# A change to a kernel

A Trainium2 kernel in raw Bass. Each change is traced through the code before it is run; then its result is given, and at the end why.

## The inputs

From the reference program:

~~~python
kernel_name = 'mk_decoder_postln_d2_seqx_r8_5b4922'
~~~

The reference program's inputs, by name, type and shape:

~~~text
x: float32 [8, 128, 256]
ctx_2048: float32 [8, 128, 256]
mask_BxSxS2_ff0: float32 [8, 128, 128]
L0_attn_Wq: float32 [256, 256]
L0_attn_bq: float32 [256]
L0_attn_Wk: float32 [256, 256]
L0_attn_bk: float32 [256]
L0_attn_Wv: float32 [256, 256]
L0_attn_bv: float32 [256]
L0_attn_Wo: float32 [256, 256]
L0_attn_bo: float32 [256]
L0_attn_alibi_slopes: float32 [16]
L0_xattn_ssm_kernel: float32 [16, 256]
L0_xattn_D: float32 [16]
L0_ffn_router_w: float32 [256, 8]
L0_ffn_router_b: float32 [8]
L0_ffn_expert_w: float32 [8, 256, 256]
L0_ffn_expert_b: float32 [8, 256]
L0_ffn_out_w: float32 [256, 256]
L0_ffn_out_b: float32 [256]
L1_attn_Wq: float32 [256, 256]
L1_attn_Wk: float32 [256, 256]
L1_attn_Wv: float32 [256, 256]
L1_attn_Wo: float32 [256, 256]
L1_attn_gamma: float32 [16]
L1_attn_beta: float32 [16]
L1_xattn_wq: float32 [256, 256]
L1_xattn_bq: float32 [256]
L1_xattn_wk: float32 [256, 256]
L1_xattn_bk: float32 [256]
L1_xattn_wv: float32 [256, 256]
L1_xattn_bv: float32 [256]
L1_xattn_wo: float32 [256, 256]
L1_xattn_bo: float32 [256]
L1_ffn_w_gate: float32 [1024, 256]
L1_ffn_w_up: float32 [1024, 256]
L1_ffn_w_down: float32 [256, 1024]
~~~

## The kernel

This version passes the check below. Parts that the changes do not touch are left out, as marked.

~~~python
from contextlib import ExitStack
import concourse.bass as bass
from concourse import mybir
F32 = mybir.dt.float32
BF16 = mybir.dt.bfloat16
ALU = mybir.AluOpType
ACT = mybir.ActivationFunctionType
AX = mybir.AxisListType
B, S, D = 8, 128, 256
H, HD = 16, 16
PAD = 32
LANES, GROUPS = 4, 4
KC = D // 128
MH, MD = 16, 8
E = 8
FF = 1024
FC = FF // 128
LN_EPS = 1e-5
Q_EPS = 1e-8
ACT_EPS = 1e-5
ROUND = 1.5 * 2.0 ** 23
A, MIX, MOE, LIN, CROSS, FFN = range(6)
ATT = {A: 0, LIN: 1, CROSS: 2}
STG = {A: 0, MOE: 1, LIN: 2}
SEMAPHORES = """
# ... lines 26 to 38 left out
LOADS = "x x_rest const a a_small ctx toep moe moe_small moe_bias lin cross mask ffn0 ffn1 ffn2".split()
def loop(eng, visit, first):
    with eng.Fori(first // 2, B // 2) as t:
        visit(2 * t, 0)
        visit(2 * t + 1, 1)
OPEN, REST = "open", "rest"
HEADS, RESIDUAL = "heads", "residual"
def join(tail, last, head, first, after=None, order=None):
# ... lines 47 to 60 left out
def at(s, skew):
    e = s - skew
    return e if not isinstance(s, int) or 0 <= e < B else None
def half_of(n, j):
    return 2 * n - 1 + j
def past(e, first):
    return not isinstance(e, int) or e >= first
def build(nc, t_in, out):
    st = ExitStack()
    with st:
        def sb(name, shape, dt=F32):
            return st.enter_context(nc.sbuf_tensor(name, shape, dt))
        def psum(name, shape, dt=F32):
            return st.enter_context(nc.psum_tensor(name, shape, dt))
# ... lines 75 to 116 left out
        c_swb = sb("c_swb", [128, 2, D])
# ... lines 118 to 159 left out
        sx = sb("sx", [128, 2])
# ... lines 161 to 185 left out
        expert_h = big[:, :, 0:2048].rearrange("p r (q n) -> p r q n", q=E // 2)
        q_sc = big[:, 1, 2048:2560].rearrange("p (r n) -> p r n", r=2)
        o8 = big[:, 1, 2560:3072].rearrange("p (r n) -> p r n", r=2)
        c_diag = shared[:, 0:512].rearrange("p (j n) -> p j n", j=2 * KC)
# ... lines 190 to 203 left out
        g0 = psum("g0", [128, 512])
        g1 = psum("g1", [128, 512])
        g2 = psum("g2", [128, 512])
        g3 = psum("g3", [128, 512])
        m = {n: st.enter_context(nc.semaphore(n)) for n in SEMAPHORES}
        load = {n: st.enter_context(nc.semaphore("load_" + n)) for n in LOADS}
        block = st.enter_context(nc.Block())
        def entry(t, b):
            return t[:, b, :] if isinstance(b, int) else t[:, bass.ds(b, 1), :]
        def heads(ap):
            return ap.rearrange("p (h d) -> p h d", d=HD)
        def half(ap):
            return ap.bitcast(BF16)
        @block.sync
        def _(sp):
            def get(dst, name, group):
                sp.dma_start(dst, t_in[name]).then_inc(load[group], 16)
# ... lines 221 to 246 left out
            get(beta[:, :], "beta", "lin")
            get(c_raw[:, :, :, :], "c_raw", "cross")
            get(c_wk[:, :, :], "c_wk", "cross")
            get(c_wv[:, :, :], "c_wv", "cross")
            get(c_bias[:, :, :], "c_bias", "cross")
            get(mask_sb[:, :, :], "mask", "mask")
            get(had[:, :, :], "had", "mask")
# ... lines 254 to 263 left out
        def _(pe):
            def turn(dst, src, idm, n=KC):
                for c in range(n):
                    last = pe.transpose(dst[:, c * 128:(c + 1) * 128], src[:, c * 128:(c + 1) * 128], idm[:, :])
                return last
            def product(dst, lhs_t, w):
                n = w.shape[1]
                for c in range(n):
                    last = pe.matmul(dst, lhs_t[:, c * 128:(c + 1) * 128], w[:, c, :], start=(c == 0), stop=(c == n - 1))
                return last
            def attention(layer, base, stage_base):
                cross = layer == CROSS
                idm = ident_h if cross else ident
                def weighted_sum(v, vp, halves=(0, 1)):
                    w = probs_t if cross else probs[:, vp, :]
                    pe.wait_ge(m["v"], base + (min(v + 2, B) if isinstance(v, int) else v + 2))
                    for j in halves:
                        if cross:
                            pe.wait_ge(m["pt"], half_of(v + 1, j))
                        else:
                            pe.wait_ge(m["probs"], half_of(base + v + 1, j))
                        for g in range(GROUPS):
                            for i in (2 * j, 2 * j + 1):
                                last = pe.matmul(g2[32 * i:32 * i + 32, g * S:(g + 1) * S], v_aug[:, vp, LANES * g + i, :],
                                                 w[:, i * 512 + g * S:i * 512 + (g + 1) * S], start=True, stop=True)
                    if j == 1:
                        last.then_inc(m["pv"], 1)
                def project(f, p):
                    if cross:
                        pe.wait_ge(m["xt"], base + f + 1)
                        product(g1[:, 0:D], xi_t[:, p, :], c_wint[:, 0, :, :]).then_inc(m["qk_ps"], 1)
                    else:
                        pe.wait_ge(m["xt"], base + f + 1)
                        product(g1[:, :], x_t[:, p, :], (a_wqk if layer == A else l_wqk)[:, :, :]).then_inc(m["qk_ps"], 1)
                def project_keys(f, p):
                    pe.wait_ge(m["ctx_staged"], f + 1)
                    product(g1[:, D:2 * D], ctx_s[:, p, :, :].rearrange("p c s -> p (c s)"), c_wk[:, :, :])
                def project_values(f, p):
                    if cross:
                        if isinstance(f, int) and f == 0:
                            pe.wait_ge(m["pv_sb"], base)
                        ctx = ctx_s[:, p, :, :].rearrange("p c s -> p (c s)")
                        product(g2[:, 0:D], ctx, c_wv[:, :, :]).then_inc(m["v_ps"], 1)
                    else:
                        product(g2[:, 0:D], x_t[:, p, :], (a_wv if layer == A else l_wv)[:, :, :]).then_inc(m["v_ps"], 1)
                def turn_sums(z, p):
                    if layer > A or past(z, 1):
                        pe.wait_ge(m["ln_sum"], layer * B + z)
                    pe.wait_ge(m["pv_sb"], base + z + 1)
                    turn(g3, o_sum[:, p, :], ident, GROUPS).then_inc(m["sum_ps"], 1)
                def turn_heads(z, p):
                    if cross:
                        pe.wait_ge(m["o_int"], z + 1)
                        turn(half(g3[:, 0:128]), oi[:, p, :], idm).then_inc(m["ot_ps"], 1)
                    else:
                        pe.wait_ge(m["o_n"], base + z + 1)
                        turn(g3, o_n[:, p, :], idm).then_inc(m["ot_ps"], 1)
                def output(z, p):
                    pe.wait_ge(m["ot"], base + z + 1)
                    if cross:
                        product(g3[:, D:2 * D], oi_t[:, p, :], c_wint[:, 1, :, :]).then_inc(m["out_ps"], 1)
                    else:
                        product(g3[:, D:2 * D], o_t[:, p, :], (a_wo if layer == A else l_wo)[:, :, :]).then_inc(m["out_ps"], 1)
                def turn_qk(f, p):
                    n = base + f + 1
                    pe.wait_ge(m["q_pad"], n)
                    turn(g0, q_pad[:, p, :, :].rearrange("p h d -> p (h d)"), ident, GROUPS).then_inc(m["qt_ps"], 1)
                    pe.wait_ge(m["k_pad"], n)
                    turn(g1, k_pad[:, p, :, :].rearrange("p h d -> p (h d)"), ident, GROUPS).then_inc(m["kt_ps"], 1)
                def score(f, v, p):
                    n = base + f + 1
                    pe.wait_ge(m["qt"], n)
                    pe.wait_ge(m["kt"], n)
                    rows = HD + 2 if layer == A else HD
                    for j in range(2):
                        if cross and v is not None:
                            pe.wait_ge(m["pt"], half_of(v + 1, j))
                        elif cross:
                            pe.wait_ge(m["scores_read"], 4 * B)
                        elif past(f, 1):
                            pe.wait_ge(m["scores_read"], half_of(n - 1, j))
                        elif layer == LIN:
                            pe.wait_ge(m["gelu"], E // 2 * B)
                        for g in range(GROUPS):
                            for i in (2 * j, 2 * j + 1):
                                lane = slice(32 * i, 32 * i + rows)
                                k, q = k_t[lane, p, g * S:(g + 1) * S], q_t[lane, p, g * S:(g + 1) * S]
                                a, b = (q, k) if cross else (k, q)
                                last = pe.matmul(sc[:, i, g * S:(g + 1) * S], a, b, start=True, stop=True)
                        last.then_inc(m["scores"], 1)
                def turn_weights(v, vp):
                    for j in range(2):
                        pe.wait_ge(m["cross_exped"], half_of(v + 1, j))
                        for i in (2 * j, 2 * j + 1):
                            last = turn(sc[:, i, :], probs[:, vp, i * 512:(i + 1) * 512], ident, GROUPS)
                        last.then_inc(m["pt_ps"], 1)
                def visit(s, p, part=None):
                    f, v, z = at(s, 0), at(s, 1), at(s, 2)
                    if f is not None and part != REST:
                        if cross:
                            pe.wait_ge(m["x_int"], f + 1)
                            turn(half(g0[:, 0:128]), xi[:, p, :], idm).then_inc(m["xt_ps"], 1)
                            project_keys(f, p)
                        else:
                            pe.wait_ge(m["x_staged"], stage_base + f + 1)
                            turn(g0, xs[:, p, :], idm).then_inc(m["xt_ps"], 1)
                    if z is not None and part != REST:
                        turn_sums(z, p)
                    if f is not None and part != REST:
                        project(f, p)
                        if layer == LIN:
                            project_values(f, p)
                    if part == OPEN:
                        return
                    if layer == A and z is not None:
                        turn_heads(z, p)
                    if f is not None and layer != LIN:
                        project_values(f, p)
                    if layer == LIN and z is not None:
                        turn_heads(z, p)
                    if layer == LIN and v is not None:
                        weighted_sum(v, 1 - p, (0,))
                    if z is not None and not cross:
                        output(z, p)
                    if cross and f is None and z is not None:
                        turn_heads(z, p)
                        output(z, p)
                    if f is not None:
                        turn_qk(f, p)
                    if layer == LIN and v is not None:
                        weighted_sum(v, 1 - p, (1,))
                    if layer == A and v is not None:
                        weighted_sum(v, 1 - p)
                    if cross and v is not None:
                        turn_weights(v, 1 - p)
                    if cross and f is not None and z is not None:
                        turn_heads(z, p)
                        output(z, p)
                    if f is not None:
                        score(f, v, p)
                    if cross and v is not None:
                        weighted_sum(v, 1 - p)
                return visit
            pe.wait_ge(load["const"], 48)
            pe.wait_ge(load["a"], 48)
            visit_a = attention(A, 0, 0)
            join(None, 0, visit_a, 2)
            loop(pe, visit_a, 2)
            def cross_weights():
                pe.wait_ge(m["w_int"], 1)
                for w in range(2):
                    for ic in range(KC):
                        for oc in range(KC):
                            at_col = (w * KC + ic) * D + oc * 128
                            last = pe.transpose(half(g0[:, :])[:, at_col:at_col + 128],
                                                c_int[:, w, oc, ic * 128:(ic + 1) * 128], ident_h[:, :])
                last.then_inc(m["w_int_ps"], 1)
                for j in range(2 * KC):
                    last = pe.matmul(g1[:, j * 128:(j + 1) * 128], ones[:, :], c_diag[:, j, :], start=True, stop=True)
                last.then_inc(m["w_scale_ps"], 1)
            visit_a(B, 0)
            visit_a(B + 1, 1)
            def convolve(h):
                pe.wait_ge(m["kv"], KC * (h + 1))
                if h >= 2:
                    pe.wait_ge(m["y_q"], KC * (h - 1))
                r = h % 2
                pe.matmul(sc[:, 2 * r, :], toep[:, h, 0:128], kv[:, r, 0, :], start=True, stop=True).then_inc(m["y_ps"], 1)
                pe.matmul(sc[:, 2 * r + 1, :], toep[:, h, 128:256], kv[:, r, 0, :], start=True, stop=False)
                pe.matmul(sc[:, 2 * r + 1, :], toep[:, h, 0:128], kv[:, r, 1, :], start=False, stop=True).then_inc(m["y_ps"], 1)
            pe.wait_ge(m["toep_ready"], 2)
            pe.wait_ge(m["scores_read"], 2 * B)
            for b in range(B):
                if b == B - 1:
                    convolve(0)
                pe.wait_ge(m["x"], b + 1)
                if b >= 2:
                    pe.wait_ge(m["mix_xt"], b - 1)
                turn((g0, g1)[b % 2], x_res[:, b, :], ident).then_inc(m["mix_xt_ps"], 1)
            convolve(1)
            pe.wait_ge(m["mix_xt"], B)
# ... lines 445 to 454 left out
            def visit_moe(s, p):
# ... lines 456 to 464 left out
                if f is not None:
                    pe.wait_ge(m["moe_xt"], f + 1)
                    product(g1[:, 0:E], x_t[:, p, :], router_w[:, :, :]).then_inc(m["logits"], 1)
                    for q in range(E // 2):
                        if past(f, 1):
# ... lines 470 to 480 left out
            def moe_out(z, p):
                if past(z, 1):
                    pe.wait_ge(m["ln_sum"], MOE * B + z)
                pe.wait_ge(m["moe_ot"], z + 1)
                product(g3[:, 0:D], o_t[:, p, :], out_w[:, :, :]).then_inc(m["moe_out_ps"], 1)
# ... lines 486 to 499 left out
            def rotated(v, p, j):
                if isinstance(v, int) and v == 0 and j == 1:
                    pe.wait_ge(m["ln_sum"], FFN * B)
                if past(v, 1):
                    pe.wait_ge(m["had_sb"], half_of(v, j))
                for q in range(2):
                    dst = (g2, g3)[j][:, q * 256:(q + 1) * 256]
                    lo, hi = (f_ht[:, p, c * 128:(c + 1) * 128] for c in (2 * j + q, 2 * j + q + 4))
                    pe.matmul(dst, lo, had[:, 0:2, :], start=True, stop=False)
                    last = pe.matmul(dst, hi, had[:, 1:3, :], start=False, stop=True)
                last.then_inc(m["had_ps"], 1)
            def visit_ffn(s, p, part=None):
                f, v, z = at(s, 0), at(s, 1), at(s, 2)
                if v is not None:
# ... lines 514 to 516 left out
                    for j in range(2):
                        turn((g0, g1)[j], f_h[:, 1 - p, j * 512:(j + 1) * 512], ident, FC // 2).then_inc(m["ht_ps"], 1)
                    pe.wait_ge(m["ht"], half_of(v + 1, 0))
                if f is not None and part != REST:
                    pe.wait_ge(m["x_int"], B + f + 1)
                    turn(half(g0[:, 0:128]), xi[:, p, :], ident_h).then_inc(m["ffn_xt_ps"], 1)
                if part == OPEN:
                    return
                if v is not None:
# ... lines 526 to 542 left out
                if z is not None:
                    pe.wait_ge(m["z_int"], z + 1)
                    turn(half(g1[:, :]), f_zi[:, p, :], ident_h, FC).then_inc(m["zt_ps"], 1)
                    pe.wait_ge(m["zt"], z + 1)
                    product(g0[:, D:2 * D], f_zt[:, p, :], f_down[:, :, :]).then_inc(m["ffn_out_ps"], 1)
            visit_cross(B, 0)
            visit_ffn(0, 0, OPEN)
            visit_cross(B + 1, 1, OPEN)
            visit_ffn(0, 0, REST)
            visit_cross(B + 1, 1, REST)
            pe.wait_ge(load["mask"], 32)
            visit_ffn(1, 1)
# ... lines 555 to 557 left out
        def _(act):
            def attention(layer, base):
                def banks(j):
                    return sc[:, 2 * j:2 * j + 2, :].rearrange("p i n -> p (i n)")
                def weights(p, j):
                    return probs[:, p, j * 1024:(j + 1) * 1024]
                def summed(v, vp):
                    act.wait_ge(m["pv"], base + v + 1)
                    act.activation(o_sum[:, vp, :], g2[:, :], ACT.Copy).then_inc(m["pv_sb"], 1)
                def turned(n, p):
                    act.wait_ge(m["qt_ps"], n)
                    act.activation(q_t[:, p, :], g0[:, :], ACT.Copy).then_inc(m["qt"], 1)
                    act.wait_ge(m["kt_ps"], n)
                    act.activation(k_t[:, p, :], g1[:, :], ACT.Copy).then_inc(m["kt"], 1)
                def visit(s, p, part=None):
                    f, v = at(s, 0), at(s, 1)
                    n = base + f + 1 if f is not None else None
                    if layer == CROSS:
                        if f is not None and part != REST:
                            act.wait_ge(m["xt_ps"], n)
                            act.activation(xi_t[:, p, :], half(g0[:, 0:128]), ACT.Copy).then_inc(m["xt"], 1)
                        if v is not None and part != REST:
                            for j in range(2):
                                act.wait_ge(m["maxed"], half_of(v + 1, j))
                                for h in range(j * H // 2, (j + 1) * H // 2):
                                    w = probs[:, 1 - p, h * S:(h + 1) * S]
                                    last = act.activation(w, w, ACT.Exp, bias=mx[:, 1 - p, h:h + 1])
                                last.then_inc(m["cross_exped"], 1)
                        if part == OPEN:
                            return
                        if f is not None:
                            turned(n, p)
                        if v is not None:
                            for j in range(2):
                                act.wait_ge(m["pt_ps"], half_of(v + 1, j))
                                act.activation(probs_t[:, j * 1024:(j + 1) * 1024], banks(j), ACT.Copy).then_inc(m["pt"], 1)
                        if v is not None:
                            summed(v, 1 - p)
                        return
                    if layer == LIN and f is not None:
                        act.wait_ge(m["qk_c"], f + 1)
                        act.activation(qk_sq[:, p, :], qk_c[:, p, :], ACT.Square).then_inc(m["qk_sq"], 1)
                        act.wait_ge(m["qk_var"], f + 1)
                        act.activation(qk_sd[:, p, :], qk_var[:, p, :], ACT.Sqrt, scale=1.0 / HD, bias=eps_col[:, :])\
                           .then_inc(m["qk_sd"], 1)
                    if f is not None:
                        turned(n, p)
                    if v is not None:
                        summed(v, 1 - p)
                    if f is not None:
                        for j in range(2):
                            act.wait_ge(m["scores"], half_of(n, j))
                            if layer == A:
                                act.activation(weights(p, j), banks(j), ACT.Tanh, scale=1.0 / (30.0 * HD ** 0.5))\
                                   .then_inc(m["scores_read"], 1)
                                act.wait_ge(m["scores_read"], half_of(n, j))
                                act.activation(weights(p, j), weights(p, j), ACT.Exp, scale=30.0).then_inc(m["exped"], 1)
                            else:
                                act.activation(weights(p, j), banks(j), ACT.Square, scale=HD ** -0.5).then_inc(m["scores_read"], 1)
# ... lines 617 to 627 left out
            act.wait_ge(m["w_scale_ps"], 1)
            act.activation(c_swb[:, :, :].rearrange("p w n -> p (w n)"), g1[:, :], ACT.Copy).then_inc(m["cross_ready"], 1)
            def visit_moe(s, p):
                f = at(s, 0)
                if f is not None:
                    for q in range(E // 2):
                        act.wait_ge(m["h_ps"], 4 * f + q + 1)
                        act.activation(expert_h[:, p, q, :], sc[:, q, :], ACT.Gelu_apprx_tanh).then_inc(m["gelu"], 1)
# ... lines 636 to 643 left out
            def rotated(v, p, j):
                act.wait_ge(m["had_ps"], half_of(v + 1, j))
                act.activation(f_w[:, p, j * 512:(j + 1) * 512], (g2, g3)[j][:, :], ACT.Copy).then_inc(m["had_sb"], 1)
            def visit_ffn(s, p):
                f, v, z = at(s, 0), at(s, 1), at(s, 2)
                if v is not None:
                    for j in range(2):
                        act.wait_ge(m["ht_ps"], half_of(v + 1, j))
                        act.activation(f_ht[:, 1 - p, j * 512:(j + 1) * 512], (g0, g1)[j][:, :], ACT.Copy).then_inc(m["ht"], 1)
                if f is not None:
                    act.wait_ge(m["ffn_xt_ps"], f + 1)
# ... lines 655 to 663 left out
                if z is not None:
                    act.wait_ge(m["zt_ps"], z + 1)
                    act.activation(f_zt[:, p, :], half(g1[:, :]), ACT.Copy).then_inc(m["zt"], 1)
            join(visit_cross, B, visit_ffn, 2)
            loop(act, visit_ffn, 2)
            join(visit_ffn, B + 1, None, 0)
        @block.gpsimd
        def _(pool):
# ... lines 672 to 675 left out
            pool.wait_ge(m["const_ready"], 4)
            def power(dst, base, exponent, done):
                pool.tensor_tensor(dst, base, exponent, ALU.pow).then_inc(done, 1)
            def norms(layer, skew, bias=None):
                def visit(s, p, part=None):
                    if part == REST:
                        return
                    f, z = at(s, 0), at(s, skew)
                    zp = (p + skew) % 2
                    if layer == MOE and f is not None:
                        pool.wait_ge(m["gate_shift"], f + 1)
                        power(ge[:, p, :], euler[:, :], gs[:, p, :], m["gate_exp"])
                    if layer == CROSS and f is not None:
                        if past(f, 2):
                            pool.wait_ge(m["v_ps"], 2 * B + f - 1)
                            pool.sem_inc(m["ctx_free"], 1)
                        src = ctx_t[:, :, f, :] if isinstance(f, int) else ctx_t[:, :, bass.ds(f, 1), :]
                        pool.tensor_copy(ctx_s[:, p, :, :], src).then_inc(m["ctx_staged"], 1)
                    if z is not None:
                        if bias is not None:
                            pool.tensor_tensor(xb[:, zp, :], entry(x_res, z), bias, ALU.add).then_inc(m["xb"], 1)
                        n = layer * B + z + 1
                        pool.wait_ge(m["ln_var"], n)
                        power(rstd[:, zp:zp + 1], veps[:, zp:zp + 1], neghalf[:, 0:1], m["ln_rstd"])
                return visit
            def products(h):
                ch = slice(MD * h, MD * (h + 1))
                if h >= 2:
                    pool.wait_ge(m["y_ps"], 2 * (h - 1))
                for c in range(KC):
                    k = ctx_t[:, c, :, ch]
                    pool.tensor_tensor(kv[:, h % 2, c, :].rearrange("p (b i j) -> p b i j", b=B, i=MD),
                                       k.unsqueeze(3).to_broadcast([128, B, MD, MD]),
                                       k.unsqueeze(2).to_broadcast([128, B, MD, MD]), ALU.mult).then_inc(m["kv"], 1)
# ... lines 710 to 739 left out
            def ternary_total(first, last):
                ks = slice(first, last + 1)
                pool.wait_ge(m["ffn_abs"], last + 1)
                pool.partition_all_reduce(f_total[:, ks], f_abs[:, ks], 128, bass.bass_isa.ReduceOp.add).then_inc(m["ffn_total"], 1)
            join(visit_moe, B + 1, visit_lin, 2)
            ternary_total(0, 1)
            loop(pool, visit_lin, 2)
            pool.wait_ge(load["cross"], 64)
            visit_cross = norms(CROSS, 3, c_bias[:, 3, :])
            def after(k):
                if k == 1:
                    pool.wait_ge(m["x"], CROSS * B)
                    ternary_total(2, 2)
# ... lines 753 to 759 left out
        def _(dve):
            def stage(layer, b, p):
                if layer > A:
                    dve.wait_ge(m["x"], (layer - 1) * B + b + 1)
                elif isinstance(b, int) and b == 1:
                    dve.wait_ge(load["x_rest"], 16)
                dve.tensor_scalar(xs[:, p, :], entry(x_res, b), 1.0, None, ALU.mult).then_inc(m["x_staged"], 1)
            def to_integers(src, big8, dst, scalar, factor, lo, hi, clip, add, done, n):
                dve.tensor_scalar(big8, src, scalar, factor, ALU.mult, ALU.mult).then_inc(clip, 1)
                dve.wait_ge(clip, n)
                dve.tensor_scalar(big8, big8, lo, hi, ALU.max, ALU.min).then_inc(add, 1)
                dve.wait_ge(add, n)
                dve.tensor_scalar(dst, big8, ROUND, -ROUND, ALU.add, ALU.add).then_inc(done, 1)
            def int8_scale(am, s, p, done):
                dve.tensor_scalar(s[:, p:p + 1], am[:, p:p + 1], 1.0 / 127.0, Q_EPS, ALU.mult, ALU.max).then_inc(done, 1)
            def norm_stats(n, p):
                dve.wait_ge(m["ln_sum"], n)
                dve.bn_stats(stats[:, p, :], y[:, p, :]).then_inc(m["ln_stats"], 1)
                dve.wait_ge(m["ln_stats"], n)
                dve.sem_inc(m["hold"], 1)
                dve.bn_aggr(mv[:, p, :], stats[:, p, :]).then_inc(m["ln_mv"], 1)
                dve.wait_ge(m["ln_mv"], n)
                dve.tensor_scalar(veps[:, p:p + 1], mv[:, p, 1:2], LN_EPS, None, ALU.add).then_inc(m["ln_var"], 1)
            def norm_apply(b, n, p):
                dve.wait_ge(m["ln_rstd"], n)
                dve.tensor_scalar(entry(x_res, b), y[:, p, :], mv[:, p, 0:1], rstd[:, p:p + 1],
                                  ALU.subtract, ALU.mult).then_inc(m["x"], 1)
            def attention(layer, base):
                bias = c_bias if layer == CROSS else a_bias
                def causal(p, j):
                    w = probs[:, p, j * 1024:(j + 1) * 1024].rearrange("p (h s) -> p h s", s=S)
                    dve.tensor_tensor(w, w, keep[:, :].unsqueeze(1).to_broadcast([128, H // 2, S]), ALU.mult).then_inc(m["probs"], 1)
                def normalise(z, p):
                    n = base + z + 1
                    dve.wait_ge(m["sum_ps"], n)
                    weighted = g3[:, :].rearrange("p (h d) -> p h d", d=PAD)
# ... lines 796 to 804 left out
                def values(f, p):
                    dve.wait_ge(m["v_ps"], base + f + 1)
                    dst = v_aug[:, p, :, 0:HD]
                    if layer == LIN:
                        dve.tensor_copy(dst, heads(g2[:, 0:D])).then_inc(m["v"], 1)
                    else:
                        dve.tensor_tensor(dst, heads(g2[:, 0:D]), heads(bias[:, 2, :]), ALU.add).then_inc(m["v"], 1)
                def keys(p):
                    dve.tensor_tensor(k_pad[:, p, :, 0:HD], heads(g1[:, D:2 * D]), heads(bias[:, 1, :]), ALU.add).then_inc(m["k_pad"], 1)
                def queries(p):
                    dve.tensor_tensor(q_pad[:, p, :, 0:HD], heads(g1[:, 0:D]), heads(bias[:, 0, :]), ALU.add).then_inc(m["q_pad"], 1)
                def heads_out(z, p):
                    dve.wait_ge(m["ot_ps"], base + z + 1)
                    dve.tensor_copy(o_t[:, p, :], g3[:, 0:D]).then_inc(m["ot"], 1)
                def visit_cross(s, p, part=None):
                    f, v, z, o = at(s, 0), at(s, 1), at(s, 2), at(s, 3)
                    op = 1 - p
                    if o is not None:
                        no = layer * B + o + 1
                        dve.wait_ge(m["out_ps"], base + o + 1)
                        dve.scalar_tensor_tensor(y[:, op, :], g3[:, D:2 * D], so[:, op:op + 1], c_swb[:, 1, :], ALU.mult, ALU.mult)\
                           .then_inc(m["out_scaled"], 1)
                    f_in = f if part != REST else None
                    if f_in is not None:
                        x, n = entry(x_res, f), f + 1
# ... lines 830 to 832 left out
                    if o is not None:
                        dve.wait_ge(m["out_scaled"], o + 1)
                        dve.wait_ge(m["xb"], 2 * B + o + 1)
                        dve.tensor_tensor(y[:, op, :], y[:, op, :], xb[:, op, :], ALU.add).then_inc(m["ln_sum"], 1)
                    if f_in is not None:
                        dve.wait_ge(m["x_amax"], n)
                        int8_scale(amax, sx, p, m["x_scale"])
                    if o is not None:
                        dve.wait_ge(m["ln_sum"], no)
                        dve.bn_stats(stats[:, op, :], y[:, op, :]).then_inc(m["ln_stats"], 1)
                    if f_in is not None:
                        dve.wait_ge(m["x_scale"], n)
                        dve.reciprocal(rx[:, p:p + 1], sx[:, p:p + 1]).then_inc(m["x_rec"], 1)
                    if o is not None:
                        dve.wait_ge(m["ln_stats"], no)
                        dve.sem_inc(m["hold"], 1)
                        dve.bn_aggr(mv[:, op, :], stats[:, op, :]).then_inc(m["ln_mv"], 1)
                    if f_in is not None:
                        dve.wait_ge(m["x_rec"], n)
                        dve.tensor_scalar(x8[:, p, :], x, rx[:, p:p + 1], 1.0, ALU.mult, ALU.mult).then_inc(m["x_clip"], 1)
                    if o is not None:
                        dve.wait_ge(m["ln_mv"], no)
                        dve.tensor_scalar(veps[:, op:op + 1], mv[:, op, 1:2], LN_EPS, None, ALU.add).then_inc(m["ln_var"], 1)
                    if f_in is not None:
                        dve.wait_ge(m["x_clip"], n)
                        dve.tensor_scalar(x8[:, p, :], x8[:, p, :], -127.0, 127.0, ALU.max, ALU.min).then_inc(m["x_add"], 1)
                        dve.wait_ge(m["x_add"], n)
                        dve.tensor_scalar(xi[:, p, :], x8[:, p, :], ROUND, -ROUND, ALU.add, ALU.add).then_inc(m["x_int"], 1)
                    if v is not None and part != REST:
                        rows = mask_sb[:, v, :].unsqueeze(1) if isinstance(v, int) else mask_sb[:, bass.ds(v, 1), :]
                        for j in range(2):
                            w = probs[:, op, j * 1024:(j + 1) * 1024].rearrange("p (h s) -> p h s", s=S)
                            dve.wait_ge(m["scores"], half_of(base + v + 1, j))
                            dve.scalar_tensor_tensor(w, sc[:, 2 * j:2 * j + 2, :].rearrange("p i (g s) -> p (i g) s", s=S), HD ** -0.5,
                                                     rows.to_broadcast([128, H // 2, S]), ALU.mult, ALU.add).then_inc(m["masked"], 1)
                            dve.wait_ge(m["masked"], half_of(v + 1, j))
                            dve.tensor_reduce(mx[:, op, j * H // 2:(j + 1) * H // 2], w, AX.X, ALU.max, negate=True)\
                               .then_inc(m["maxed"], 1)
                    if part == OPEN:
                        return
                    if o is not None:
                        norm_apply(o, no, op)
                    if z is not None:
                        nz = base + z + 1
                        weighted = g3[:, :].rearrange("p (h d) -> p h d", d=PAD)
                        dve.wait_ge(m["sum_ps"], nz)
                        dve.reciprocal(rec[:, p, :], weighted[:, :, HD]).then_inc(m["rec"], 1)
                    if f is not None:
                        dve.wait_ge(m["qk_ps"], base + f + 1)
                        dve.scalar_tensor_tensor(q_sc[:, p, :], g1[:, 0:D], sx[:, p:p + 1], c_swb[:, 0, :], ALU.mult, ALU.mult)\
                           .then_inc(m["q_scaled"], 1)
                        keys(p)
                        dve.wait_ge(m["q_scaled"], f + 1)
                        dve.tensor_tensor(q_pad[:, p, :, 0:HD], heads(q_sc[:, p, :]), heads(bias[:, 0, :]), ALU.add).then_inc(m["q_pad"], 1)
                    if z is not None:
                        dve.wait_ge(m["rec"], nz)
                        dve.tensor_tensor(heads(o_n[:, p, :]), weighted[:, :, 0:HD],
                                          rec[:, p, :].unsqueeze(2).to_broadcast([128, H, HD]), ALU.mult).then_inc(m["o_n"], 1)
                    if f is not None:
                        values(f, p)
                    if z is not None:
                        dve.wait_ge(m["o_n"], nz)
                        dve.tensor_reduce(oamax[:, p:p + 1], o_n[:, p, :], AX.X, ALU.max, apply_absolute_value=True).then_inc(m["o_amax"], 1)
                        dve.wait_ge(m["o_amax"], z + 1)
                        int8_scale(oamax, so, p, m["o_scale"])
                    if z is not None:
                        dve.wait_ge(m["o_scale"], z + 1)
                        dve.reciprocal(ro[:, p:p + 1], so[:, p:p + 1]).then_inc(m["o_rec"], 1)
                        dve.wait_ge(m["o_rec"], z + 1)
                        to_integers(o_n[:, p, :], o8[:, p, :], oi[:, p, :], ro[:, p:p + 1], 1.0, -127.0, 127.0,
                                    m["o_clip"], m["o_add"], m["o_int"], z + 1)
                        dve.wait_ge(m["ot_ps"], nz)
                        dve.tensor_copy(oi_t[:, p, :], half(g3[:, 0:128])).then_inc(m["ot"], 1)
                def residual(z, p):
                    nz = layer * B + z + 1
                    dve.wait_ge(m["out_ps"], base + z + 1)
                    if layer == A:
                        dve.wait_ge(m["xb"], z + 1)
                        dve.tensor_tensor(y[:, p, :], g3[:, D:2 * D], xb[:, p, :], ALU.add).then_inc(m["ln_sum"], 1)
                    else:
                        dve.tensor_tensor(y[:, p, :], g3[:, D:2 * D], entry(x_res, z), ALU.add).then_inc(m["ln_sum"], 1)
                    norm_stats(nz, p)
                    norm_apply(z, nz, p)
                def visit(s, p, part=None):
                    f, v, z = at(s, 0), at(s, 1), at(s, 2)
                    if part == RESIDUAL:
                        residual(z, p)
                        return
                    probs_ready = m["exped" if layer == A else "scores_read"]
                    n = base + f + 1 if f is not None else None
                    if f is not None and part != REST:
                        stage(layer, f, p)
                        dve.wait_ge(m["xt_ps"], n)
                        dve.tensor_copy(x_t[:, p, :], g0[:, 0:D]).then_inc(m["xt"], 1)
                    if part == OPEN:
                        return
                    if z is not None:
                        normalise(z, p)
                    if v is not None:
                        dve.wait_ge(probs_ready, half_of(base + v + 1, 0))
                        causal(1 - p, 0)
                        if layer == LIN:
                            dve.wait_ge(probs_ready, half_of(base + v + 1, 1))
                            causal(1 - p, 1)
                    if f is not None:
                        dve.wait_ge(m["qk_ps"], n)
                        if layer == A:
                            queries(p)
                            keys(p)
                        else:
                            groups = qk_c[:, p, :].rearrange("p (g d) -> p g d", d=HD)
                            dve.tensor_tensor(groups, g1[:, :].rearrange("p (g d) -> p g d", d=HD),
                                              beta[:, :].unsqueeze(1).to_broadcast([128, 2 * H, HD]), ALU.add).then_inc(m["qk_c"], 1)
                    if f is not None and layer == LIN:
                        values(f, p)
                    if z is not None:
                        heads_out(z, p)
                    if f is not None:
                        if layer == A:
                            values(f, p)
                        else:
                            dve.wait_ge(m["qk_sq"], f + 1)
                            dve.tensor_reduce(qk_var[:, p, :], qk_sq[:, p, :].rearrange("p (g d) -> p g d", d=HD), AX.X, ALU.add)\
                               .then_inc(m["qk_var"], 1)
                    if f is not None and layer == LIN:
                        dve.wait_ge(m["qk_sd"], f + 1)
                        dve.reciprocal(qk_rstd[:, p, :], qk_sd[:, p, :]).then_inc(m["qk_rstd"], 1)
                        dve.wait_ge(m["qk_rstd"], f + 1)
                        for j, (dst, done) in enumerate(((q_pad, m["q_pad"]), (k_pad, m["k_pad"]))):
                            dve.tensor_tensor(dst[:, p, :, 0:HD], heads(qk_c[:, p, j * D:(j + 1) * D]),
                                              qk_rstd[:, p, j * H:(j + 1) * H].unsqueeze(2).to_broadcast([128, H, HD]),
                                              ALU.mult).then_inc(done, 1)
                    if v is not None and layer == A:
                        dve.wait_ge(probs_ready, half_of(base + v + 1, 1))
                        causal(1 - p, 1)
                    if z is not None and part != HEADS:
                        residual(z, p)
                return visit_cross if layer == CROSS else visit
# ... lines 971 to 982 left out
            def bias_parts():
                dve.wait_ge(load["moe_bias"], 48)
                dve.tensor_copy(row_sel_h[:, :, :], row_sel[:, :, :]).then_inc(m["bias_parts"], 1)
                for k in range(2):
                    dve.tensor_copy(moe_part, moe_b).then_inc(m["bias_parts"], 1)
                    dve.wait_ge(m["bias_parts"], 2 * k + 2)
                    dve.scalar_tensor_tensor(moe_b, moe_part, part_sel[:, k:k + 1], moe_b, ALU.mult, ALU.add).then_inc(m["bias_parts"], 1)
                    dve.wait_ge(m["bias_parts"], 2 * k + 3)
                dve.tensor_copy(moe_b3[:, :], moe_b).then_inc(m["bias_parts"], 1)
            def feature_map_weights():
                dve.wait_ge(load["lin"], 80)
                W = l_wqk[:, :, :].rearrange("p c (g d) -> p (c g) d", d=HD)
                G = KC * 2 * H
# ... lines 996 to 1005 left out
            def cross_scales():
                dve.wait_ge(load["cross"], 64)
                rows = c_raw[:, :, :, :].rearrange("p w c n -> p (w c) n")
                dve.tensor_reduce(c_sw[:, :], rows, AX.X, ALU.max, apply_absolute_value=True).then_inc(m["cross_prep"], 1)
                dve.wait_ge(m["cross_prep"], 1)
                dve.tensor_scalar(c_sw[:, :], c_sw[:, :], 1.0 / 127.0, Q_EPS, ALU.mult, ALU.max).then_inc(m["cross_prep"], 1)
                dve.wait_ge(m["cross_prep"], 2)
                dve.reciprocal(c_rw[:, :], c_sw[:, :]).then_inc(m["cross_prep"], 1)
                dve.wait_ge(m["cross_prep"], 3)
                for j in range(2 * KC):
                    dve.tensor_scalar(rows[:, j, :], rows[:, j, :], c_rw[:, j:j + 1], None, ALU.mult).then_inc(m["cross_prep"], 1)
                    dve.tensor_scalar(c_diag[:, j, :], ident[:, :], c_sw[:, j:j + 1], None, ALU.mult).then_inc(m["cross_prep"], 1)
            def cross_integers():
                rows = c_raw[:, :, :, :].rearrange("p w c n -> p (w c) n")
                ints = c_int[:, :, :, :].rearrange("p w c n -> p (w c) n")
                dve.wait_ge(m["cross_prep"], 11)
                dve.tensor_scalar(rows, rows, -127.0, 127.0, ALU.max, ALU.min).then_inc(m["cross_prep"], 1)
                dve.wait_ge(m["cross_prep"], 12)
                dve.tensor_scalar(ints, rows, ROUND, -ROUND, ALU.add, ALU.add).then_inc(m["w_int"], 1)
            dve.wait_ge(load["x"], 16)
            visit_a = attention(A, 0)
            def after(k):
                if k == 0:
                    bias_parts()
                elif k == 2:
                    feature_map_weights()
                elif k == 3:
                    cross_scales()
            join(None, 0, visit_a, 4, after)
            loop(dve, visit_a, 4)
            def after(k):
                if k == 0:
                    cross_integers()
# ... lines 1039 to 1067 left out
            def mixed_out(j):
                for b in range(j * B // 2, (j + 1) * B // 2):
                    dve.wait_ge(m["ln_rstd"], n0 + (j + 1) * B // 2)
                    dve.tensor_scalar(x_res[:, b, :], x_res[:, b, :], mix_mv[:, b, 0:1], mix_rstd[:, b:b + 1],
                                      ALU.subtract, ALU.mult).then_inc(m["x"], 1)
            mixed_out(0)
            def likeliest(f, p):
                n = f + 1
                rows, cols = (gl[:, p, :].unsqueeze(a).to_broadcast([128, E, E]) for a in (2, 1))
                dve.wait_ge(m["logits"], n)
                dve.tensor_tensor(gl[:, p, :], g1[:, 0:E], router_b[:, :], ALU.add).then_inc(m["gate_logits"], 1)
                dve.wait_ge(m["gate_logits"], n)
                dve.tensor_reduce(gm[:, p:p + 1], gl[:, p, :], AX.X, ALU.max).then_inc(m["gate_max"], 1)
# ... lines 1081 to 1090 left out
            def weigh(f, p):
                n = f + 1
                dve.wait_ge(m["gate_rank"], n)
                dve.wait_ge(m["gate_exp"], n)
                dve.scalar_tensor_tensor(gtop[:, p, :], grank[:, :], 1.5, ge[:, p, :], ALU.is_lt, ALU.mult).then_inc(m["gate_top"], 1)
                dve.wait_ge(m["gate_top"], n)
                dve.tensor_reduce(gtot[:, p:p + 1], gtop[:, p, :], AX.X, ALU.add).then_inc(m["gate_total"], 1)
                dve.wait_ge(m["gate_total"], n)
                dve.reciprocal(grec[:, p:p + 1], gtot[:, p:p + 1]).then_inc(m["gate_rec"], 1)
                dve.wait_ge(m["gate_rec"], n)
                dve.tensor_scalar(gates[:, p, :], gtop[:, p, :], grec[:, p:p + 1], None, ALU.mult).then_inc(m["gates"], 1)
            def gated_sum(f, p, q):
                dve.wait_ge(m["gelu"], 4 * f + q + 1)
                for j in range(2):
                    e = 2 * q + j
                    src = expert_h[:, p, q, j * D:(j + 1) * D]
                    if e == 0:
                        dve.tensor_scalar(o_n[:, p, :], src, gates[:, p, 0:1], None, ALU.mult).then_inc(m["moe_acc"], 1)
                    else:
                        dve.wait_ge(m["moe_acc"], E * f + e)
                        dve.scalar_tensor_tensor(o_n[:, p, :], src, gates[:, p, e:e + 1], o_n[:, p, :],
                                                 ALU.mult, ALU.add).then_inc(m["moe_acc"], 1)
# ... lines 1113 to 1141 left out
            def after(k):
                if k == 0:
                    mixed_out(1)
            join(None, 0, visit_moe, 2, after)
            loop(dve, visit_moe, 2)
            def ternary_sum(k):
                dve.wait_ge(load[f"ffn{k}"], 16)
                dve.tensor_reduce(f_abs[:, k:k + 1], w_stage[:, 2048 * (k % 2):2048 * (k % 2 + 1)], AX.X, ALU.add,
                                  apply_absolute_value=True).then_inc(m["ffn_abs"], 1)
            def ternary_scale(first, last, n):
                ks = slice(first, last + 1)
                dve.wait_ge(m["ffn_total"], n)
                dve.tensor_scalar(f_mean[:, ks], f_total[:, ks], 1.0 / (D * FF), ACT_EPS, ALU.mult, ALU.max).then_inc(m["ffn_mean"], 1)
                dve.wait_ge(m["ffn_mean"], n)
                dve.reciprocal(f_inv[:, ks], f_mean[:, ks]).then_inc(m["ffn_inv"], 1)
                for k in range(first, last + 1):
                    dve.tensor_scalar(f_fac[:, k:k + 1], f_mean[:, k:k + 1], 1.0 / (4096.0 if k == 1 else 128.0), None, ALU.mult)\
                       .then_inc(m["ffn_fac"], 1)
                dve.wait_ge(m["ffn_inv"], n)
            def ternary(k):
                src = w_stage[:, 2048 * (k % 2):2048 * (k % 2 + 1)]
                dst = w_tern[:, 2048 * k:2048 * (k + 1)]
                dve.tensor_scalar(src, src, f_inv[:, k:k + 1], -1.0, ALU.mult, ALU.max).then_inc(m["ffn_low"], 1)
                dve.wait_ge(m["ffn_low"], k + 1)
                dve.tensor_scalar(src, src, 1.0, ROUND, ALU.min, ALU.add).then_inc(m["ffn_high"], 1)
                dve.wait_ge(m["ffn_high"], k + 1)
                dve.tensor_scalar(dst, src, ROUND, None, ALU.subtract).then_inc(m["ffn_ready"], 1)
            def after(k):
                if k < 2:
                    ternary_sum(k)
                elif k == 2:
                    ternary_scale(0, 1, 1)
                    ternary(0)
                elif k == 3:
                    ternary(1)
# ... lines 1177 to 1208 left out
            def rotate(z, p):
# ... lines 1210 to 1228 left out
                to_integers(zz, u, f_zi[:, p, :], c[:, 7:8], 128.0, -128.0, 127.0, m["z_clip"], m["z_add"], m["z_int"], n)
            def visit_ffn(s, p, part=None):
                f, v, z, o = at(s, 0), at(s, 1), at(s, 2), at(s, 3)
                if f is not None and part != REST:
# ... lines 1233 to 1264 left out
def kernel(**inputs):
# ... lines 1266 to 1268 left out
    def arr(name):
        return np.asarray(inputs[name])
    def rows_in(w):
        return w.T.reshape(-1, 128, w.shape[0]).transpose(1, 0, 2)
    def on_all(*vs):
        return np.stack([np.broadcast_to(v, (128,) + v.shape) for v in vs], 1)
# ... lines 1275 to 1280 left out
    data = {
# ... lines 1282 to 1309 left out
        "part_sel": np.tile(np.array([[0, 0], [-1, 0], [-1, -1]]), (E // 2, 1)),
# ... lines 1311 to 1313 left out
    for name, v in data.items():
        v = np.ascontiguousarray(v, np.float32)
        arrays["in_" + name] = v
        aps[name] = nc.dram_tensor("in_" + name, v.shape, F32, kind="ExternalInput").ap()
    out = nc.dram_tensor("out_0_dram", (B, S, D), F32, kind="ExternalOutput").ap()
# ... lines 1319 to 1321 left out
~~~

## The check

Each version is built for the chip and then run in the instruction-level simulator with its race detector on. The run must end, and the outputs must be finite and agree with the reference within bounds. A version can fail by a data race, a semaphore race, a deadlock, NaN or inf, wrong values, a read of memory that it has not written, or a refusal by the build. The simulator fills memory that was never written with NaN and refuses most reads of bytes that still belong to an earlier tile. The race detector takes semaphore waits and drains, with what follows from them, as order. Queue order serves between TensorE's matmuls and transposes, except in the row-tile case below; on another engine it does not order a compute instruction's write after an earlier compute instruction's read, whatever the distance. It also counts as data races, when nothing orders them, two engines on one PSUM bank and 32-partition quadrant, reads included; two matmuls from different row tiles of one tiling mode into one bank and quadrant; and two Pool instructions in which different Q7 cores both read or both write the same 16 partitions, the cores being counted from each operand's start partition. A wait on an engine's compute instruction covers its earlier compute instructions. Most reads of SBUF or PSUM bytes last written under another tensor's name are refused, padding included.

## Change 1, to the kernel above

~~~diff
--- before.py
+++ after.py
@@ -351,10 +351,12 @@
                                 a, b = (q, k) if cross else (k, q)
                                 last = pe.matmul(sc[:, i, g * S:(g + 1) * S], a, b, start=True, stop=True)
                         last.then_inc(m["scores"], 1)
-                def turn_weights(v, vp):
+                def turn_weights(v, vp, between=None):
                     for j in range(2):
                         pe.wait_ge(m["cross_exped"], half_of(v + 1, j))
                         for i in (2 * j, 2 * j + 1):
+                            if i == 3 and between is not None:
+                                between()
                             last = turn(sc[:, i, :], probs[:, vp, i * 512:(i + 1) * 512], ident, GROUPS)
                         last.then_inc(m["pt_ps"], 1)
                 def visit(s, p, part=None):
@@ -367,10 +369,12 @@
                         else:
                             pe.wait_ge(m["x_staged"], stage_base + f + 1)
                             turn(g0, xs[:, p, :], idm).then_inc(m["xt_ps"], 1)
-                    if z is not None and part != REST:
+                    if z is not None and part != REST and not cross:
                         turn_sums(z, p)
                     if f is not None and part != REST:
                         project(f, p)
+                    if z is not None and part != REST and cross:
+                        turn_sums(z, p)
                         if layer == LIN:
                             project_values(f, p)
                     if part == OPEN:
@@ -394,10 +398,10 @@
                         weighted_sum(v, 1 - p, (1,))
                     if layer == A and v is not None:
                         weighted_sum(v, 1 - p)
+                    both = cross and f is not None and z is not None
                     if cross and v is not None:
-                        turn_weights(v, 1 - p)
-                    if cross and f is not None and z is not None:
-                        turn_heads(z, p)
+                        turn_weights(v, 1 - p, (lambda: turn_heads(z, p)) if both else None)
+                    if both:
                         output(z, p)
                     if f is not None:
                         score(f, v, p)
@@ -872,16 +876,17 @@
                         return
                     if o is not None:
                         norm_apply(o, no, op)
+                    if f is not None:
+                        dve.wait_ge(m["qk_ps"], base + f + 1)
+                        dve.scalar_tensor_tensor(q_sc[:, p, :], g1[:, 0:D], sx[:, p:p + 1], c_swb[:, 0, :], ALU.mult, ALU.mult)\
+                           .then_inc(m["q_scaled"], 1)
+                        keys(p)
                     if z is not None:
                         nz = base + z + 1
                         weighted = g3[:, :].rearrange("p (h d) -> p h d", d=PAD)
                         dve.wait_ge(m["sum_ps"], nz)
                         dve.reciprocal(rec[:, p, :], weighted[:, :, HD]).then_inc(m["rec"], 1)
                     if f is not None:
-                        dve.wait_ge(m["qk_ps"], base + f + 1)
-                        dve.scalar_tensor_tensor(q_sc[:, p, :], g1[:, 0:D], sx[:, p:p + 1], c_swb[:, 0, :], ALU.mult, ALU.mult)\
-                           .then_inc(m["q_scaled"], 1)
-                        keys(p)
                         dve.wait_ge(m["q_scaled"], f + 1)
                         dve.tensor_tensor(q_pad[:, p, :, 0:HD], heads(q_sc[:, p, :]), heads(bias[:, 0, :]), ALU.add).then_inc(m["q_pad"], 1)
                     if z is not None:
~~~

### Trace

1. Hunks in diff order.
 - `turn_weights` gains `between`, called before the `i == 3` transposes. It touches bank `sc[:, 3, :]`, `probs` and `pt_ps`.
 - In PE `visit`, `turn_sums` (g3, `o_sum`, `sum_ps`) keeps its place for non-cross layers and gets a second site after `project` for cross. That site is inserted directly above the two lines `if layer == LIN:` / `project_values(f, p)` (g2, `v_ps`).
 - Cross `turn_heads` (g3, `oi`, `ot_ps`) moves into the middle of `turn_weights` through a lambda; `output` still follows it.
 - In DVE `visit_cross`, the `qk_ps` wait, the `q_sc` product and `keys(p)` move ahead of the `sum_ps` wait and the `rec` reciprocal.

2. Hunk 1. `between` defaults to `None`, and the only call site is under `if cross and v is not None`. With j=0, i takes 0 and 1; with j=1, i takes 2 and 3. So `between` runs once, after `sc[:, 2, :]` has been turned and before `sc[:, 3, :]`. `last` is rebound by the i=3 `turn` after `between()`, so `last.then_inc(m["pt_ps"], 1)` still sits on the final transpose of the pair. Two increments per visit remain, which is what ACT expects with `half_of(v + 1, j)`.

3. Hunk 2, indentation. Before the change the block reads `if f is not None and part != REST:`, then `project(f, p)`, then one level in `if layer == LIN:` / `project_values(f, p)`. Which `if` owns those last two lines after the insertion? The added header `if z is not None and part != REST and cross:` stands at the same depth as the `f` header. Its body `turn_sums(z, p)` stands one level deeper, and the context line `if layer == LIN:` stands at that same deeper level. So the LIN test now belongs to the new block, guarded by `cross`.

4. What that means per layer: `cross = layer == CROSS`. Inside a block that requires `layer == CROSS`, `layer == LIN` is false. The other call is `if f is not None and layer != LIN: project_values(f, p)`, which excludes LIN. In the visitor shown, therefore, LIN never calls `project_values`. For A and CROSS the later call is intact, so they still produce one `v_ps` each per entry.

5. Who else raises `v_ps`? The printed increments are the two in `project_values`. The counts fit one per entry per attention layer: Pool waits `pool.wait_ge(m["v_ps"], 2 * B + f - 1)` in cross, which takes 16 increments to have come from A and LIN. After A, `v_ps` is 8.

6. LIN, first trip, f=0, base=8 (from `ATT = {A: 0, LIN: 1, CROSS: 2}` and the `2 * B` used for cross).
 - PE: `x_staged` wait, `turn(g0, ...)` raising `xt_ps`, then `project`, which waits `xt` 9 and raises `qk_ps` to 9. Nothing goes to g2. Later in that visit stands `turn_qk(0, 0)`, whose `pe.wait_ge(m["q_pad"], n)` has n = 9.
 - DVE: `stage`, copy to `x_t`, `xt`; it waits `qk_ps` 9, which is met, and writes `qk_c`. Then `if f is not None and layer == LIN: values(f, p)` waits `v_ps` >= 8 + 0 + 1 = 9. `v_ps` is 8.
 - The LIN `q_pad` write comes later in the same DVE visit, after `qk_var`, `qk_sd` and `qk_rstd`. DVE cannot reach it.

7. Can anything free it? PE's queue cannot pass `q_pad` >= 9. The next `v_ps` increments come from the cross visits, later on that same PE queue. ACT does `qk_sq` and then stands at `qk_var` 1, which DVE would write after `values`. So PE waits for DVE and DVE waits for PE. A later trip is never reached. `join` is partly left out, but it only arranges visits; no order of visits creates the missing LIN increments, since the visitor itself lacks the call.

8. Could an earlier failure come first? Layer A: `turn_sums` is guarded by `not cross`, which is true for A, and stands before `project` as it did. `turn_weights` is not called for A, `both` is false, and `weighted_sum` and `score` are untouched. The added lines change no code of the convolution or of MoE. So no altered access executes before LIN's first visit.

9. The cross edits, briefly, as if reached. Does `project` before `turn_sums` overwrite g1 too early? `project_keys` already wrote g1[:, D:2*D] before `turn_sums` in the old order, and `project` keeps its `xt` wait. The old reads of g1 by ACT are ahead of `kt`, which PE's previous `score` waited on. That closes.

10. `turn_sums` in cross still waits `ln_sum`, raised by the DVE add that waits `out_scaled`, the last read of g3[:, D:2*D]; `pv_sb` covers `o_sum`. That closes for g3.

11. Does `turn_heads` inside `turn_weights` make a cycle? It waits `o_int` z+1. DVE reaches `o_int` through `qk_ps`, `sum_ps` and `v_ps`, all issued by PE before `turn_weights`. None of them needs `pt_ps` or `pt`. ACT's `cross_exped` for j=1 also precedes this. No cycle. The write to g3 follows the DVE read of `weighted`, because `o_int` comes after `o_n`.

12. DVE hunk: `keys(p)` now follows the `qk_ps` wait earlier. The semaphore raised by `project` covers `project_keys`, an earlier PE instruction. `q_pad` still waits `q_scaled`, and `rec` still precedes `o_n` with its wait. Operands and engines are unchanged, so there is no legality question.

13. Weighing. The cross edits hold up on the printed lines. The deciding fault is the adopted `if layer == LIN` block: LIN's value projection vanishes, `v_ps` stays at 8, and DVE's `values` waits for 9 on every schedule. The forecast is a deadlock at the first linear-attention visit, before any cross code runs.

Verdict before the run: it deadlocks (chance of passing: 2 in 100).

### Result

The version deadlocked.

~~~text
DeadlockException: Deadlock detected!
simulate(): machine quiescent with 35 timeline(s) still parked — deadlock:
  core 0 I-1839: parked on SemWait { wait: SyncWait { sync_type: semaphore, id: 138, ant_name: Some("qk_var"), wait_mode: sem_ge_imm, wait_value: Some(1), wait_reg: None }, receive_overhead_ns: 8 }
  core 0 I-2298: parked on SemWait { wait: SyncWait { sync_type: semaphore, id: 127, ant_name: Some("ln_var"), wait_mode: sem_ge_imm, wait_value: Some(23), wait_reg: None }, receive_overhead_ns: 35 }
[cut]
~~~

## Trying a fix

Steps 3 to 7 found it: `qk_var` 1 is ACT's wait from step 7. Pool's `ln_var` 23 is MOE entry 6, likely held up behind the same DVE stop through the left-out joins. The message is cut. LIN's `project_values` must return beneath `project`.

~~~diff
--- before.py
+++ after.py
@@ -374,8 +374,8 @@
                     if f is not None and part != REST:
                         project(f, p)
+                        if layer == LIN:
+                            project_values(f, p)
                     if z is not None and part != REST and cross:
                         turn_sums(z, p)
-                        if layer == LIN:
-                            project_values(f, p)
                     if part == OPEN:
                         return
~~~

LIN again raises `v_ps` once per entry after `project`, so DVE's `values` passes 9 and goes on to `qk_var`. Cross keeps its new order and now runs for the first time. Its `turn_heads` waits `o_int`, which needs only PE work issued earlier, and `ln_sum`, `pv_sb` and `kt` still cover g3, g2 and g1. A race behind a left-out line is the remaining risk, and a small one. Chance of passing: 93 in 100.

The patched version passed the check.

The pass confirms that the missing LIN value projection was the deadlock, and shows no second fault in the cross edits under the simulator; the patched version was not run on a chip. The patch cures the fault, adds no wait and gives up nothing of the change. The cross moves ran only together, so none is proven alone. That `ln_var` 23 hung behind the same stop rests on left-out `join` lines.

## Why change 1 failed

The rule comes from the code: a wait on a semaphore count never ends when no instruction already issued, or still able to issue, can supply it. Before the change, `if layer == LIN:` stood in the block of `if f is not None and part != REST:`, so each LIN entry raised `v_ps` once and filled g2 before DVE's `values` read it. A chip run would hang too: the Trainium skill's page on hangs lists unsatisfiable semaphore waits as a cause (not run).

The trace in hindsight. The forecast of a deadlock was right. Steps 3 and 4 decided it, by asking which `if` owns the LIN lines, and step 6's count holds.

Step 6 follows LIN's first trip alone; the `ln_var` 23 wait shows that MOE entry 6 was still open. Step 7 names that `join` is partly left out, and its argument holds for any visit order. Where PE parked is not printed. Step 13's "before any cross code runs" is too wide: DVE calls `cross_scales` among layer A's visits; it is the cross visits that were not reached. Steps 9 to 12 found no fault in the cross edits; the patched version keeps those edits, so its pass supports them under the checker.

To carry over. When a new `if` is inserted above lines nested at its body's depth, check which block owns them afterwards, and count the semaphore increments per layer against each wait that needs them.
